# A change to a kernel

A Trainium2 kernel in raw Bass. Each change is traced through the code before it is run; then its result is given, and at the end why.

## The inputs

From the reference program:

~~~python
kernel_name = 'mk_decoder_postln_d1_seqx_r4_0fdf3f'
~~~

The reference program's inputs, by name, type and shape:

~~~text
x: float32 [8, 512, 256]
ctx_512: float32 [8, 1024, 128]
L0_attn_W_qkv: float32 [256, 3072]
L0_attn_RF: float32 [16, 64, 64]
L0_attn_W_out: float32 [1024, 256]
L0_attn_b_out: float32 [256]
L0_xattn_Wk: float32 [256, 256]
L0_xattn_bk: float32 [256]
L0_xattn_Wq: float32 [256, 256]
L0_xattn_bq: float32 [256]
L0_xattn_Wv: float32 [256, 256]
L0_xattn_bv: float32 [256]
L0_xattn_Wck: float32 [128, 256]
L0_xattn_bck: float32 [256]
L0_xattn_Wcq: float32 [256, 256]
L0_xattn_bcq: float32 [256]
L0_xattn_Wcv: float32 [128, 256]
L0_xattn_bcv: float32 [256]
L0_xattn_Wp: float32 [256, 256]
L0_xattn_bp: float32 [256]
L0_ffn_gate_w: float32 [8, 256]
L0_ffn_gate_b: float32 [8]
L0_ffn_w1: float32 [8, 1024, 256]
L0_ffn_b1: float32 [8, 1024]
L0_ffn_w2: float32 [8, 256, 1024]
L0_ffn_b2: float32 [8, 256]
~~~

## The kernel

This version passes the check below. Parts that the changes do not touch are left out, as marked.

~~~python
import numpy as np
import concourse.bass as bass
from concourse import mybir
from contextlib import ExitStack
F32 = mybir.dt.float32
F32R = mybir.dt.float32r
BF16 = mybir.dt.bfloat16
I32 = mybir.dt.int32
U32 = mybir.dt.uint32
ALU = mybir.AluOpType
ACT = mybir.ActivationFunctionType
AX = mybir.AxisListType
P = 128
B, T, C = 8, 512, 256
NT = T // P
KC = C // P
# ... lines 17 to 24 left out
E, HID = 8, 1024
NHC = HID // P
LN_EPS = 1e-5
STAB = 1e-6
SCALE = float(1.0 / np.sqrt(XD))
# ... lines 30 to 36 left out
JOBS = [("kf2", "D"), ("kf3", "D"), ("g0", "A"), ("ksum", "D"), ("norm", "D"),
# ... lines 38 to 43 left out
NQF = 4
NJ = len(JOBS)
JN = {name: n for n, (name, _) in enumerate(JOBS)}
ACT_AT = {name: sum(w in "AB" for _, w in JOBS[:n + 1]) for n, (name, w) in enumerate(JOBS)}
DVE_AT = {name: sum(w in "DB" for _, w in JOBS[:n + 1]) for n, (name, w) in enumerate(JOBS)}
N_ACT, N_DVE = ACT_AT["gate"], DVE_AT["gate"]
STAGED = {"kc0": (0, 0, ("qc1", "q1")), "kc1": (1, 0, ("q0", "k1")), "qc0": (0, 0, ("kc0",)), "q0": (1, 0, ("kc1",)),
          "k0": (0, T, ("kc0",)), "qc1": (0, 0, ("qc0",)), "q1": (0, T, ("k0",)), "k1": (1, T, ("kc1",))}
LAST_STAGED = ("q0", "qc1", "q1", "k1")
ST = {n: 16 * (2 if n[0] == "q" else 1) for n in STAGED}
HB = 2
PAIRS = XH // HB
SLOTS = 5
EARLY = 2
SLOT_LOADS = [sum(p % SLOTS == i for p in range(PAIRS)) for i in range(SLOTS)]
BANK = 512
MAX_SELF = [[(3, 0)], [(2, 0), (0, 384)], [(1, 0)]]
EXP_SELF = [[(0, 0)], [(1, 0), (3, 384)], [(2, 0)]]
NSELF = len(EXP_SELF)
NU = NSELF + NTC
E_COLS = [512, 512, 256] + [BANK] * NTC
NMU = 2 * NT + len(MAX_SELF)
MBANKS = 3
MAXES = NMU * HB
ERING = 4
AHEAD = 6
ROW_AFTER = 4
LAG = 2
def heads_order():
    maxima = []
    for p in range(PAIRS):
        maxima += [("max", p, m) for m in range(MAXES)]
    for p in range(PAIRS):
        at = maxima.index(("max", p, MAXES - 1)) + 1 + (ROW_AFTER if p + 1 < PAIRS else 0)
        maxima.insert(at, ("row", p, 0))
    first = maxima.index(("row", 0, 0)) + 1 + (AHEAD - ROW_AFTER)
    order, maxima = maxima[:first], maxima[first:]
    for p in range(PAIRS):
        for n in range(NU):
            order.append(("exp", p, n))
            if n == LAG + 1 and p:
                order.append(("turn", p - 1, 0))
            some = HB + (n == NU - 1)
            order += maxima[:some]
            maxima = maxima[some:]
            if n >= LAG or p:
                order.append(("weigh", *divmod(p * NU + n - LAG, NU)))
            if n == LAG - 1 and p:
                order.append(("keep", p - 1, 0))
    assert not maxima
    return order + [("weigh", PAIRS - 1, NU - LAG + n) for n in range(LAG)] + [("keep", PAIRS - 1, 0), ("turn", PAIRS - 1, 0)]
ORDER = heads_order()
RING = [e for e in ORDER if e[0] in ("max", "row", "turn")]
RING_AT = {e: n for n, e in enumerate(RING)}
# ... lines 98 to 104 stand in the diff
MAXT = B * T // TILE
# ... lines 106 to 112 stand in the diff
            tri_d, iota_d, number_d, out, nb=B):
    x2d = nc.dram_tensor("x2d", [B * T, C], F32, kind="Internal").ap()
    xs = nc.dram_tensor("xs", [NTILE, TILE, CR], F32, kind="Internal").ap()
    with nc.sbuf_tensor("onehot", [P, B * NT, E], F32) as onehot:
        attentions(nc, x, xT, ctxT, wqkT, wv_l, rf, w_out, b_out, wk, bk, wq, bq, wv, bv, wck, bck,
                   wcq, bcq, wcv, bcv, wp, bp, gate_wT, gate_b, ident_d, mask_qk, mask_kq, sel_d, fold_d,
                   onehot, x2d.rearrange("(b t) c -> b t c", b=B), xs, nb)
        experts(nc, onehot, x2d, xs, w1T, b1p, w2T, b2, ident_d, tri_d, iota_d, number_d, out)
def attentions(nc, x, xT, ctxT, wqkT, wv_l, rf, w_out, b_out, wk, bk, wq, bq, wv, bv, wck, bck,
               wcq, bcq, wcv, bcv, wp, bp, gate_wT, gate_b, ident_d, mask_qk, mask_kq, sel_d, fold_d,
               onehot, x2d, xs, nb):
    scr_k = {name: nc.dram_tensor(f"scr_{name}", [PAIRS, HB, XD, 2, w], F32, kind="Internal").ap()
             for name, w in (("k", T), ("kc", TC_))}
    scr_q = {name: nc.dram_tensor(f"scr_{name}", [PAIRS, HB, XD, 2, 2, T], F32, kind="Internal").ap()
             for name in ("q", "qc")}
    ctx = ExitStack()
    with ctx:
        def sb(name, shape, dt=F32):
            return ctx.enter_context(nc.sbuf_tensor(name, shape, dt))
        def sem(name):
            return ctx.enter_context(nc.semaphore(name))
        ident = sb("ident", [P, P])
        iden2 = sb("iden2", [P, 2, P], BF16)
        mqk2 = sb("mqk2", [P, 2, P], BF16)
        sel = sb("sel", [P, NPAIR, P], F32R)
        lowrow = sb("lowrow", [P, 1])
        rowno = sb("rowno", [P, 1], I32)
        rowin = sb("rowin", [P, 1], I32)
        onescol = sb("onescol", [P, 1])
        wqf = sb("wqf", [P, KC, LR])
        wkf = sb("wkf", [P, KC, LR])
        wvl = sb("wvl", [P, KC, LR])
        wo = sb("wo", [P, NPAIR, C])
        wq_s = sb("wq_s", [P, KC, C])
        wk_s = sb("wk_s", [P, KC, C])
        wcq_s = sb("wcq_s", [P, KC, C])
        wv_s = sb("wv_s", [P, KC, C])
        wp_s = sb("wp_s", [P, KC, C])
        wck_s = sb("wck_s", [P, C])
        wcv_s = sb("wcv_s", [P, C])
        gw_s = sb("gw_s", [P, KC, E])
        bias_c = sb("bias_c", [P, 4, KC])
        bo_bc = sb("bo_bc", [P, C])
        bp_bc = sb("bp_bc", [P, C])
        bv_bc = sb("bv_bc", [P, C])
        bcv_bc = sb("bcv_bc", [P, C])
        gb_bc = sb("gb_bc", [P, E])
        rank8 = sb("rank8", [P, E])
        x_s = sb("x_s", [P, NT, C])
        xT_s = sb("xT_s", [P, KC, T])
        ctxT_s = sb("ctxT_s", [P, TC_])
        with nc.sbuf_tensor("big_a", [P, NPAIR * T], F32) as big_a, \
                nc.sbuf_tensor("big_b", [P, NT * LR], F32) as big_b, \
                nc.sbuf_tensor("big_c", [P, NTC * XH * ZW], F32) as big_c:
# ... lines 167 to 175 left out
        g_s = big_c[:, 0:KC * LR].rearrange("p (k r) -> p k r", k=KC)
        m_s = big_c[:, KC * LR:KC * LR + NPAIR * C].rearrange("p (j c) -> p j c", j=NPAIR)
# ... lines 178 to 192 left out
        with nc.sbuf_tensor("x1T", [P, KC, T], F32) as x1T:
# ... lines 194 to 209 left out
        lg = sb("lg", [P, NT, E])
        lmax = sb("lmax", [P, NT])
        lw = sb("lw", [P, NT, E])
# ... lines 213 to 231 left out
        s_ln = sem("s_ln")
# ... lines 233 to 244 left out
        s_past = sem("s_past")
# ... lines 246 to 248 left out
        s_pace = sem("s_pace")
# ... lines 250 to 257 left out
        blank = x1[:].rearrange("p i c -> p (i c)")[:, 0:BLANKS * CR]
        NZ = NTILE * TILE // (P * BLANKS)
        assert NZ * P * BLANKS == NTILE * TILE
        @block.sync
        def _(sp):
# ... lines 263 to 292 left out
            for dst, src in ((bo_bc, b_out), (bp_bc, bp), (bv_bc, bv), (bcv_bc, bcv), (gb_bc, gate_b)):
                const(dst[:], src.rearrange("(a c) -> a c", a=1).broadcast_to([P, dst.shape[1]]))
# ... lines 295 to 301 left out
            for n in range(NZ):
                sp.dma_start(xs_flat[:, n * BLANKS * CR:(n + 1) * BLANKS * CR], blank).then_inc(s_blank, 16)
# ... lines 304 to 316 left out
            def stored(b, names):
                for n in names:
                    sp.wait_ge(s_st[n], cur(b, ST[n], ST[n]))
                    sp.sem_inc(s_pace, 1)
            def free_slot(b, p):
                if p >= SLOTS:
                    sp.wait_ge(s_sc, cur(b, NEXP, (p - SLOTS + 1) * NU))
                    sp.sem_inc(s_pace, 1)
                if p == SLOTS - 1:
                    sp.wait_ge(s_tile, cur(b, NJ, JN["v"] + 1))
                    sp.sem_inc(s_pace, 1)
            def load_keys(name, p, at, done):
                src = scr_k[name][p].rearrange("a r w t -> (a r w) t")
                rows, cols = src.shape
                sp.dma_start(hk[p % SLOTS][:, at:at + cols].bitcast(F32),
                             src.unsqueeze(1).broadcast_to([rows, 2, cols])).then_inc(done, 16)
# ... lines 333 to 342 left out
            with sp.Fori(0, nb) as b:
# ... lines 344 to 350 left out
                sp.sem_inc(s_pace, 1)
# ... lines 352 to 359 left out
                sp.sem_inc(s_pace, 1)
                following = sp.snap((b + 1) % nb)
                for p in range(EARLY, PAIRS):
# ... lines 363 to 369 left out
                    if p == PAIRS // 2 - 1:
                        sp.wait_ge(s_xb, cur(b, 2, 1))
                        sp.sem_inc(s_pace, 1)
                        sp.wait_ge(s_tile, cur(b, NJ, JN["v"] + 1))
                        sp.sem_inc(s_pace, 1)
                        load_x(following)
                sp.wait_ge(s_ln, cur(b, 2, 2))
                sp.sem_inc(s_pace, 1)
# ... lines 378 to 382 left out
        def _(pool):
# ... lines 384 to 386 left out
            nc.gpsimd.iota(rowno[:], [[0, 1]], base=0, channel_multiplier=1).then_inc(s_rows, 1)
# ... lines 388 to 390 left out
            with pool.Fori(0, nb) as b:
                pool.wait_ge(s_x, (b + 1) * 48)
                pool.wait_ge(s_dve, cur(b, N_DVE, DVE_AT["proj1"] - N_DVE))
                for i in range(NT):
                    last = nc.gpsimd.tensor_tensor(xb[:, i, :], x_s[:, i, :], bo_bc[:], ALU.add)
                last.then_inc(s_xb, 1)
                pool.wait_ge(s_dve, cur(b, N_DVE, DVE_AT["kf1"] - N_DVE))
                nc.gpsimd.tensor_tensor(psum01, phik[:, 0, :], phik[:, 1, :], ALU.add).then_inc(s_psum, 1)
                pool.wait_ge(s_dve, cur(b, N_DVE, DVE_AT["kf3"]))
                nc.gpsimd.tensor_tensor(psum23, phik[:, 2, :], phik[:, 3, :], ALU.add).then_inc(s_psum, 1)
                pool.wait_ge(s_psum, cur(b, 3, 2))
                nc.gpsimd.tensor_tensor(psum01, psum01, psum23, ALU.add).then_inc(s_psum, 1)
                pool.wait_ge(s_tile, cur(b, NJ, JN["attn1"] + 1))
                pool.sem_inc(s_past, 1)
                nc.gpsimd.memset(vca[:, :, :, XD:ZW], 1.0).then_inc(s_vone, 1)
                pool.wait_ge(s_ln, cur(b, 2, 1))
                for i in range(NT):
                    last = nc.gpsimd.tensor_tensor(xb[:, i, :], x1[:, i, :], bp_bc[:], ALU.add)
                last.then_inc(s_xb, 1)
                for p in range(PAIRS):
                    for n in range(NSELF):
                        k = p * NU + n
                        pool.wait_ge(s_exp, cur(b, NEXP, k + 1))
                        pool.sem_inc(s_past, 1)
# ... lines 415 to 420 left out
        def _(pe):
            mm, tr = nc.tensor.matmul, nc.tensor.transpose
# ... lines 423 to 428 left out
            for n in range(4):
                q, c = n // 2, n % 2
                for j in range(NPAIR):
                    last = mm(ps[n][:, j * P:(j + 1) * P], wqkT_s[:, q * NPAIR + j, c * P:(c + 1) * P],
                              rfbd[:, j, :], start=True, stop=True)
                last.then_inc(s_wprod, 1)
            def job(b, name, fill, act=None, dve=None):
# ... lines 436 to 438 left out
                former, who = JOBS[prev]
                a = [ACT_AT[former] - back * N_ACT] if who == "A" else []
                d = [DVE_AT[former] - back * N_DVE] if who != "A" else []
# ... lines 442 to 448 left out
            def ring_slot(b, entry):
                n = RING_AT[entry]
                if n >= MBANKS:
                    kind, p, _ = former = RING[n - MBANKS]
                    if kind == "row":
                        pe.wait_ge(s_mrow, cur(b, PAIRS, p + 1))
                    else:
                        pe.wait_ge(s_red, cur(b, NRED, RED_AT[former]))
                return mbank[n % MBANKS]
            def max_unit(b, p, m):
# ... lines 459 to 465 left out
                if n >= 2 * NT:
                    for t, col in MAX_SELF[n - 2 * NT]:
                        w = (t + 1) * P
                        mm(pb[:, col:col + w], hq[i][at, t * P:(t + 1) * P], hk[i][at, 0:w], start=True, stop=False)
                        for half in range(2):
                            last = mm(pb[:, col + w - P:col + w], iden2[at, half, :], mqk2[at, half, :],
                                      start=False, stop=half == 1)
                else:
                    t, half = divmod(n, 2)
                    last = mm(pb, hq[i][at, T + t * P:T + (t + 1) * P],
# ... lines 476 to 483 left out
            def exp_scores(b, p, n):
# ... lines 485 to 491 left out
                neg = [minus[at, w:w + 1].broadcast_to([HROW, P]) for at in rows]
                if n < NSELF:
                    for j, col in EXP_SELF[n]:
                        w = T - j * P
                        for a, at in enumerate(rows):
                            mm(pb[a][:, col:col + w], hk[i][at, j * P:(j + 1) * P], hq[i][at, j * P:T],
                               start=True, stop=False)
                        for a, at in enumerate(rows):
                            last = mm(pb[a][:, col:col + w], neg[a], mrow[p % 2][at, j * P:T], start=False, stop=True)
                else:
                    j = n - NSELF
                    for a, at in enumerate(rows):
                        mm(pb[a], hk[i][at, T + j * P:T + (j + 1) * P], hq[i][at, T:2 * T], start=True, stop=False)
                    for a, at in enumerate(rows):
                        last = mm(pb[a], neg[a], mrow[p % 2][at, :], start=False, stop=True)
                last.then_inc(s_sc, 1)
            def weigh(b, p, n):
# ... lines 509 to 518 left out
                for j, col in (EXP_SELF[n] if own else [(n - NSELF, 0)]):
                    first = j if own else 0
                    for f in range(2):
# ... lines 522 to 524 left out
                        for a in range(HB):
# ... lines 526 to 530 left out
                            last = mm(z[row:row + ZW, (2 - len(tiles)) * P:2 * P], (va if own else vca)[:, j, p * HB + a, :], weights,
# ... lines 532 to 541 left out
            def qfeat(i):
                def fill(t):
                    for a in range(2):
                        j = 2 * i + a
                        for c in range(KC):
                            last = mm(t[:, a * T:(a + 1) * T], wqf[:, c, j * P:(j + 1) * P],
                                      xT_s[:, c, :], start=c == 0, stop=c == KC - 1)
                    return last
                return fill
            def kfeat(i):
                def fill(t):
                    for half in range(2):
                        for c in range(KC):
                            last = mm(t[:, half * 512:(half + 1) * 512], xT_s[:, c, i * P:(i + 1) * P],
                                      wkf[:, c, half * 512:(half + 1) * 512], start=c == 0, stop=c == KC - 1)
# ... lines 557 to 573 left out
            with pe.Fori(0, nb) as b:
                for i in range(2, NT):
                    job(b, f"kf{i}", kfeat(i))
                def gprod(m):
                    def fill(t):
                        for half in range(2):
                            for i in range(NT):
                                last = mm(t[:, half * 512:(half + 1) * 512], x_s[:, i, m * P:(m + 1) * P],
# ... lines 582 to 585 left out
                def fsum(t):
                    for j in range(NPAIR):
                        last = mm(t[:, j:j + 1], psum01[:, j * P:(j + 1) * P], onescol[:], start=True, stop=True)
# ... lines 589 to 591 left out
                def normprod(t):
                    for j in range(NPAIR):
                        q = j % NQ * QUAD
                        last = mm(t[q:q + QUAD, 0:T], ksbd[:, j * QUAD:(j + 1) * QUAD], phiq[:, j, :],
# ... lines 596 to 600 left out
                def kvprod(t):
                    for j in range(NPAIR):
                        for c in range(KC):
                            last = mm(t[:, j * P:(j + 1) * P], wvl[:, c, j * P:(j + 1) * P],
                                      g_s[:, c, j * P:(j + 1) * P], start=c == 0, stop=c == KC - 1)
                    return last
                def kcprod(m):
                    def fill(t):
                        for half in range(2):
                            last = mm(t[:, half * 512:(half + 1) * 512], wck_s[:, m * P:(m + 1) * P],
# ... lines 611 to 615 left out
                def mprod(k):
                    def fill(t):
                        for a in range(4):
                            j = 4 * k + a
                            last = mm(t[:, a * C:(a + 1) * C], kvbd[:, j, :], wo[:, j, :], start=True, stop=True)
                        return last
                    return fill
                def spread(k):
                    def fill(t):
                        for a in range(2):
                            last = mm(t[:, a * T:(a + 1) * T], sel[:, 2 * k + a, :], rT[:], start=True, stop=True)
# ... lines 627 to 634 left out
                def attn(half):
                    def fill(t):
                        for a in range(2):
                            i = 2 * half + a
                            for j in range(NPAIR):
                                last = mm(t[:, a * C:(a + 1) * C], phiq[:, j, i * P:(i + 1) * P], m_s[:, j, :],
# ... lines 641 to 645 left out
                def vcprod(k):
                    def fill(t):
                        for a in range(4):
                            last = mm(t[:, a * C:(a + 1) * C], ctxT_s[:, (4 * k + a) * P:(4 * k + a + 1) * P],
# ... lines 650 to 655 left out
                def turn(src):
                    def fill(t):
                        for c in range(KC):
# ... lines 659 to 662 left out
                pe.wait_ge(s_ln, cur(b, 2, 1))
                job(b, "x1T", turn(x1))
                def proj(w, m):
                    def fill(t):
                        for c in range(KC):
                            last = mm(t[:, 0:T], w[:, c, m * P:(m + 1) * P], x1T[:, c, :],
                                      start=c == 0, stop=c == KC - 1)
                        return last
                    return fill
                def rows(src, w, tiles=range(NT)):
                    def fill(t):
                        for n, i in enumerate(tiles):
                            for c in range(KC):
                                last = mm(t[:, n * C:(n + 1) * C], src[:, c, i * P:(i + 1) * P], w[:, c, :],
                                          start=c == 0, stop=c == KC - 1)
# ... lines 678 to 704 left out
                pe.wait_ge(s_ln, cur(b, 2, 2))
                job(b, "x2T", turn(x1))
                job(b, "kf1", kfeat(1))
                def gate(t):
                    for i in range(NT):
                        for c in range(KC):
                            last = mm(t[:, i * E:(i + 1) * E], x1T[:, c, i * P:(i + 1) * P], gw_s[:, c, :],
                                      start=c == 0, stop=c == KC - 1)
# ... lines 713 to 715 left out
        def _(act):
# ... lines 717 to 720 left out
            def relu_q(i, t):
                nc.scalar.activation(phiq[:, 2 * i:2 * i + 2, :], t[:].rearrange("p (a t) -> p a t", a=2),
                                     ACT.Relu).then_inc(s_act, 1)
# ... lines 724 to 728 left out
            with act.Fori(0, nb) as b:
# ... lines 730 to 733 left out
                nc.scalar.activation(g_s[:, 0, :], t[:], ACT.Copy).then_inc(s_act, 1)
                def high_part(name, bias_n, m, w):
# ... lines 736 to 739 left out
                    nc.scalar.activation(stage[:, stg, 0, at:at + w], t[:, 0:w], ACT.Identity,
                                         bias=bias_c[:, bias_n, m:m + 1]).then_inc(s_act, 1)
# ... lines 742 to 745 left out
                nc.scalar.activation(kvbd[0:LD, :, 0:LD], tv[0:LD, :, 0:LD], ACT.Copy)
                nc.scalar.activation(kvbd[LD:P, :, LD:P], tv[LD:P, :, LD:P], ACT.Copy).then_inc(s_act, 1)
                for k in range(2):
                    t = full(f"m{k}")
                    nc.scalar.activation(m_s[:, 4 * k:4 * k + 4, :], t[:].rearrange("p (a c) -> p a c", a=4),
                                         ACT.Copy).then_inc(s_act, 1)
                high_part("kc1", 1, 1, TC_)
                t = full("x1T")
                nc.scalar.activation(x1T[:], t[:].rearrange("p (c t) -> p c t", c=KC), ACT.Copy).then_inc(s_act, 1)
# ... lines 755 to 758 left out
                def maxima_rows(p):
# ... lines 760 to 763 left out
                    nc.scalar.activation(mrow[p % 2][:], mbank[n % MBANKS], ACT.Copy).then_inc(s_mrow, 1)
# ... lines 765 to 771 left out
                def keep(p):
# ... lines 773 to 775 left out
                    nc.scalar.activation(zk[:].rearrange("p w t -> p (w t)"), zbank, ACT.Copy).then_inc(s_keep, 1)
# ... lines 777 to 784 left out
                nc.scalar.activation(yT_s, t[:].rearrange("p (c t) -> p c t", c=KC), ACT.Copy).then_inc(s_act, 1)
# ... lines 786 to 788 left out
                nc.scalar.activation(x1T[:], t[:].rearrange("p (c t) -> p c t", c=KC), ACT.Copy).then_inc(s_act, 1)
        @block.vector
        def _(dve):
# ... lines 792 to 795 left out
            dve.sem_inc(s_ln, 2)
# ... lines 797 to 808 left out
            for e in range(E):
                v.memset(rank8[:, e:e + 1], float(E - e))
            v.memset(zk[:], 0.0).then_inc(s_setup, 1)
            dve.wait_ge(s_setup, 1)
            for n in range(BLANKS):
                last = v.memset(blank[:, n * CR + C:(n + 1) * CR], NOBODY)
            last.then_inc(s_setup, 1)
            for n, w in enumerate((wqf, wkf)):
                for c in range(KC):
# ... lines 818 to 840 left out
            with dve.Fori(0, nb) as b:
                def step(ins):
                    steps[0] += 1
                    ins.then_inc(s_dstep, 1)
                    dve.wait_ge(s_dstep, b * NSTEP + steps[0])
# ... lines 846 to 859 left out
                step(v.tensor_scalar(den[:], t[:, 0:T], STAB, None, ALU.add))
                step(v.reciprocal(den[:], den[:]))
                step(v.tensor_copy(rhi[:], den[:]))
                v.scalar_tensor_tensor(rT[:], rhi[:].bitcast(F32), lowrow[:, 0:1], den[:], ALU.mult, ALU.add).then_inc(s_dve, 1)
                t = full("g1")
                v.tensor_copy(g_s[:, 1, :], t[:]).then_inc(s_dve, 1)
                def low_part(name, bias_n, m, w):
# ... lines 867 to 869 left out
                    for c in range(0, w, 512):
                        last = v.scalar_tensor_tensor(stage[:, stg, 1, at + c:at + c + 512], t[:, c:c + 512],
                                                      bias_c[:, bias_n, m:m + 1],
                                                      stage[:, stg, 0, at + c:at + c + 512].bitcast(F32), ALU.add, ALU.subtract)
# ... lines 874 to 879 left out
                def residual(name, half):
                    t = full(name)
                    i = slice(2 * half, 2 * half + 2)
                    v.tensor_tensor(r_s[:, i, :], t[:, 0:2 * C].rearrange("p (i c) -> p i c", i=2), xb[:, i, :],
                                    ALU.add).then_inc(s_dve, 1)
# ... lines 885 to 887 left out
                    step(last)
                def layer_norm():
                    layer_norm_steps(v, step, r_s, x1, stats, mv, nwt, nwi, s_ln)
# ... lines 891 to 896 left out
                for k in range(2):
                    t = full(f"vc{k}")
                    for a in range(4):
                        last = v.tensor_tensor(vca[:, 4 * k + a, :, 0:XD],
                                               t[:, a * C:(a + 1) * C].rearrange("p (h d) -> p h d", h=XH),
                                               bcv_bc[:].rearrange("p (h d) -> p h d", h=XH), ALU.add)
# ... lines 903 to 909 left out
                for i in range(NT):
                    last = v.tensor_tensor(va[:, i, :, 0:XD],
                                           t[:, i * C:(i + 1) * C].rearrange("p (h d) -> p h d", h=XH),
                                           bv_bc[:].rearrange("p (h d) -> p h d", h=XH), ALU.add)
# ... lines 914 to 934 left out
                def results(p):
# ... lines 936 to 938 left out
                    step(v.reciprocal(rec[:], tv[:, :, XD]))
                    v.tensor_tensor(yn[:], tv[:, :, 0:XD], rec[:].unsqueeze(2).broadcast_to([P, 2 * NT * HB, XD]),
# ... lines 941 to 943 left out
                    v.tensor_tensor(y_s[:, :, p * HB * XD:(p + 1) * HB * XD], rows[:, 0], rows[:, 1], ALU.add).then_inc(s_ys, 1)
# ... lines 945 to 959 left out
                step(v.tensor_tensor(lg[:], t[:, 0:NT * E].rearrange("p (i e) -> p i e", i=NT),
                                     gb_bc[:].unsqueeze(1).broadcast_to([P, NT, E]), ALU.add))
                step(v.reduce_max(lmax[:], lg[:], AX.X))
                step(v.tensor_tensor(lw[:], lg[:], lmax[:].unsqueeze(2).broadcast_to([P, NT, E]), ALU.is_ge))
                step(v.tensor_tensor(lw[:], lw[:], rank8[:].unsqueeze(1).broadcast_to([P, NT, E]), ALU.mult))
                step(v.reduce_max(lmax[:], lw[:], AX.X))
                v.tensor_tensor(onehot[:, bass.ds(b * NT, NT), :], lw[:],
                                lmax[:].unsqueeze(2).broadcast_to([P, NT, E]), ALU.is_equal).then_inc(s_dve, 1)
            assert steps[0] == NSTEP, steps[0]
def layer_norm_steps(v, step, src, dst, stats, mv, nwt, nwi, done, n=NT):
    even, odd = stats[:, :, 1:3], stats[:, :, 4:6]
    v.tensor_tensor(mv[:, 0:2, :].rearrange("p w i -> p i w"), even, odd, ALU.add)
    step(v.tensor_tensor(mv[:, 2, :], stats[:, :, 1], stats[:, :, 4], ALU.subtract))
    v.tensor_scalar(mv[:, 0, :], mv[:, 0, :], 0.5, None, ALU.mult)
    v.tensor_scalar(mv[:, 1, :], mv[:, 1, :], 1.0 / C, LN_EPS, ALU.mult, ALU.add)
    step(v.scalar_tensor_tensor(mv[:, 3, :], mv[:, 2, :], 0.25, mv[:, 2, :], ALU.mult, ALU.mult))
    ve = nwt[:, 0, :]
    step(v.tensor_tensor(ve, mv[:, 1, :], mv[:, 3, :], ALU.add))
    step(v.tensor_scalar(nwi[:, 0, :], ve.bitcast(I32), 1, None, ALU.logical_shift_right))
    step(v.tensor_scalar(nwi[:, 1, :], nwi[:, 0, :], -1.0, float(0x5F3759DF), ALU.mult, ALU.add))
    y0 = nwi[:, 1, :].bitcast(F32)
    for k in range(3):
        a, t2, y1 = nwt[:, 1, :], nwt[:, 2, :], nwt[:, 3 + k % 2, :]
        step(v.scalar_tensor_tensor(a, y0, -0.5, y0, ALU.mult, ALU.mult))
        step(v.tensor_tensor(t2, a, ve, ALU.mult))
        step(v.scalar_tensor_tensor(y1, t2, 1.5, y0, ALU.add, ALU.mult))
        y0 = y1
    for i in range(n):
        last = v.tensor_scalar(dst[:, i, :], src[:, i, :], mv[:, 0, i:i + 1], y0[:, i:i + 1],
                               ALU.subtract, ALU.mult)
    last.then_inc(done, 1)
def experts(nc, onehot, x2d, xs, w1T, b1p, w2T, b2, ident_d, tri_d, iota_d, number_d, out):
    ctx = ExitStack()
    with ctx:
        def sb(name, shape, dt=F32):
            return ctx.enter_context(nc.sbuf_tensor(name, shape, dt))
        def sem(name):
            return ctx.enter_context(nc.semaphore(name))
        J = B * NT
        ident = sb("e_ident", [P, P])
        tri = sb("tri", [P, P])
        ones = sb("ones", [P, P])
        iota = sb("iota", [P, J])
        number = sb("number", [P, J])
        x2s = sb("x2s", [P, J, CR])
        within = sb("within", [P, J, E])
        cnt = sb("cnt", [P, J, E])
        cum = [sb(f"cum{i}", [P, J, E]) for i in range(2)]
        big = sb("big", [P, E, MAXT])
        mt = sb("mt", [P, MAXT])
        tiles = sb("tiles", [P, E])
        st = [sb(f"st{i}", [P, E]) for i in range(2)]
        eidf = sb("eidf", [P, NTILE])
        eidc = sb("eidc", [P, NTILE, E])
        eid = sb("eid", [P, NTILE], I32)
# ... lines 1015 to 1023 stand in the diff
        xinT = [sb(f"xinT{i}", [P, KC, TILE]) for i in range(2)]
        hT = [sb(f"hT{i}", [P, NHC, TILE]) for i in range(2)]
        yr = sb("yr", [P, TH, C])
        yo = [sb(f"yo{i}", [P, TH, C]) for i in range(2)]
        stats = sb("e_stats", [P, TH, 6])
        mv = sb("e_mv", [P, 4, TH])
        nwt = sb("e_nwt", [P, 5, TH])
        nwi = sb("e_nwi", [P, 2, TH], I32)
# ... lines 1032 to 1038 stand in the diff
        s_x2 = sem("e_x2")
        s_one = sem("e_ones")
        s_cnt = sem("e_cnt")
        s_step = sem("e_step")
# ... lines 1043 to 1048 stand in the diff
        s_base = sem("e_base")
        s_h = sem("e_h")
        s_ha = sem("e_ha")
        s_y = sem("e_y")
# ... lines 1053 to 1062 stand in the diff
                sp.dma_start(dst[:], src).then_inc(s_c, 16)
# ... lines 1064 to 1078 stand in the diff
            load_rows(0, 0)
# ... lines 1080 to 1093 stand in the diff
        @block.gpsimd
        def _(pool):
            pool.wait_ge(s_x2, 16 * B)
            pool.wait_ge(s_route, 1)
            xs_rows = xs.rearrange("t r c -> (t r) c")
            for j in range(J):
                nc.gpsimd.indirect_dma_start(
# ... lines 1101 to 1113 stand in the diff
                pool.wait_ge(s_ln, tt * 2 + (i + 1))
                pool.sem_inc(s_past, 1)
                for n in range(TH):
# ... lines 1117 to 1138 stand in the diff
                for k in range(KC):
                    for n in range(TH):
                        last = tr(px[:, k * TILE + n * P:k * TILE + (n + 1) * P], xin[i][:, n, k * P:(k + 1) * P], ident[:])
# ... lines 1142 to 1157 stand in the diff
                    pe.wait_ge(s_in[1 - i], tt * IN_DMA + (i + 1) * IN_DMA)
# ... lines 1159 to 1168 stand in the diff
                for i in range(2):
                    tile(tt, i)
            tile(NTILE // 2, 0, False)
        @block.scalar
# ... lines 1173 to 1188 stand in the diff
                    copy_turned(1 - i)
            with act.Fori(0, NTILE // 2) as tt:
                for i in range(2):
                    tile(tt, i)
            tile(NTILE // 2, 0, False)
        @block.vector
        def _(dve):
            v = nc.vector
            steps = [0]
            def step(ins):
                steps[0] += 1
                ins.then_inc(s_step, 1)
                dve.wait_ge(s_step, steps[0])
            v.memset(ones[:], 1.0).then_inc(s_one, 1)
            dve.wait_ge(s_c, 64)
# ... lines 1204 to 1211 stand in the diff
                v.tensor_copy(dst[:, 0:k, :], src[:, 0:k, :])
                step(v.tensor_tensor(dst[:, k:J, :], src[:, k:J, :], src[:, 0:J - k, :], ALU.add))
                src, k, n = dst, 2 * k, n + 1
            total, other = src, cum[n % 2]
            step(v.tensor_tensor(big[:], mt[:].unsqueeze(1).broadcast_to([P, E, MAXT]),
                                 total[:, J - 1, :].unsqueeze(2).broadcast_to([P, E, MAXT]), ALU.is_lt))
            step(v.reduce_sum(tiles[:], big[:], AX.X))
            step(v.memset(st[0][:, 0:1], 0.0))
            step(v.tensor_copy(st[0][:, 1:E], tiles[:, 0:E - 1]))
            src, k, n = st[0], 1, 1
            while k < E:
                dst = st[n % 2]
                v.tensor_copy(dst[:, 0:k], src[:, 0:k])
                step(v.tensor_tensor(dst[:, k:E], src[:, k:E], src[:, 0:E - k], ALU.add))
                src, k, n = dst, 2 * k, n + 1
            first, firstrow = src, st[n % 2]
            step(v.tensor_scalar(firstrow[:], first[:], float(TILE), None, ALU.mult))
            step(v.tensor_tensor(other[:], total[:], cnt[:], ALU.subtract))
            step(v.tensor_tensor(other[:], other[:], within[:], ALU.add))
            step(v.tensor_tensor(other[:], other[:], firstrow[:].unsqueeze(1).broadcast_to([P, J, E]), ALU.add))
# ... lines 1232 to 1238 stand in the diff
            dve.sem_inc(s_yr, 2)
            routed = steps[0]
            steps[0] = 0
            dve.wait_ge(s_route, 2)
            def tile(tt, i):
                def tile_step(ins):
                    steps[0] += 1
                    ins.then_inc(s_step, 1)
                    dve.wait_ge(s_step, tt * E_STEPS + (routed + steps[0]))
                dve.wait_ge(s_y, tt * 2 + (i + 2))
                dve.wait_ge(s_base, tt * 2 + (i + 2))
                v.tensor_tensor(yr[:], py[i][:, :, 0:C], base[i][:], ALU.add).then_inc(s_yr, 1)
                dve.wait_ge(s_yr, tt * 2 + (i + 3))
# ... lines 1252 to 1258 stand in the diff
                for i in range(2):
                    tile(tt, i)
            assert steps[0] == E_STEPS, steps[0]
            steps[0] = 0
            tile(NTILE // 2, 0)
_ORDER = ("x xT ctxT wqkT wv_l rf w_out b_out wk bk wq bq wv bv wck bck wcq bcq wcv bcv wp bp "
          "gate_wT gate_b w1T b1p w2T b2 ident mask_qk mask_kq sel fold tri iota number").split()
def kernel(**inputs):
    from concourse import bacc as _bacc
    from concourse.bass_utils import run_bass_kernel_spmd as _run
    d = {k: np.asarray(v) for k, v in inputs.items()}
    c = np.ascontiguousarray
    w_qkv = d["L0_attn_W_qkv"]
    a = {
        "x": d["x"], "xT": c(d["x"].transpose(0, 2, 1)), "ctxT": c(d["ctx_512"].transpose(0, 2, 1)),
        "wqkT": c(w_qkv[:, :2 * LR].T), "wv_l": c(w_qkv[:, 2 * LR:]), "rf": d["L0_attn_RF"],
        "w_out": d["L0_attn_W_out"], "b_out": d["L0_attn_b_out"],
        "gate_wT": c(d["L0_ffn_gate_w"].T), "gate_b": d["L0_ffn_gate_b"],
        "w1T": c(d["L0_ffn_w1"].transpose(0, 2, 1)),
        "b1p": c(d["L0_ffn_b1"].reshape(E, NHC, P).transpose(0, 2, 1)),
        "w2T": c(d["L0_ffn_w2"].transpose(0, 2, 1)), "b2": d["L0_ffn_b2"],
    }
    for n in ("k", "q", "v", "ck", "cq", "cv", "p"):
        a["w" + n], a["b" + n] = d["L0_xattn_W" + n], d["L0_xattn_b" + n]
    at = np.arange(P)
    a["ident"] = np.eye(P, dtype=np.float32)
    a["mask_qk"] = np.where(at[None, :] <= at[:, None], 0, NEG).astype(np.float32)
    a["mask_kq"] = np.where(at[:, None] <= at[None, :], 0, NEG).astype(np.float32)
    a["sel"] = np.zeros((3 * LH, NPAIR, P), np.float32)
    for h in range(LH):
        a["sel"][[h, 2 * LH + h], h // 2, h % 2 * LD:(h % 2 + 1) * LD] = 1
    a["fold"] = np.zeros((P, P), np.float32)
    for q in range(HG):
        for d in range(VW):
            a["fold"][q * HP + d, q * RW + d % RW] = 1
    a["tri"] = (at[:, None] < at[None, :]).astype(np.float32)
    a["iota"] = np.ascontiguousarray(np.broadcast_to(np.arange(B * NT, dtype=np.float32), (P, B * NT)))
    a["number"] = a["iota"] * P + at[:, None].astype(np.float32)
    nc = _bacc.Bacc("TRN2", target_bir_lowering=False, num_devices=1)
    arrays, args = {}, []
    for name in _ORDER:
        arrays[f"in_{name}"] = c(a[name])
        args.append(nc.dram_tensor(f"in_{name}", a[name].shape, mybir.dt.from_np(a[name].dtype), kind="ExternalInput").ap())
    args.append(nc.dram_tensor("out_0", (B, T, C), F32, kind="ExternalOutput").ap())
    decoder(nc, *args)
    r = _run(nc, [arrays], core_ids=[0])
    return r.results[0]["out_0"]
~~~

## The check

Each version is built for the chip and then run in the instruction-level simulator with its race detector on. The run must end, and the outputs must be finite and agree with the reference within bounds. A version can fail by a data race, a semaphore race, a deadlock, NaN or inf, wrong values, a read of memory that it has not written, or a refusal by the build. The simulator fills memory that was never written with NaN and refuses most reads of bytes that still belong to an earlier tile. The race detector takes semaphore waits and drains, with what follows from them, as order. Queue order serves between TensorE's matmuls and transposes, except in the row-tile case below; on another engine it does not order a compute instruction's write after an earlier compute instruction's read, whatever the distance. It also counts as data races, when nothing orders them, two engines on one PSUM bank and 32-partition quadrant, reads included; two matmuls from different row tiles of one tiling mode into one bank and quadrant; and two Pool instructions in which different Q7 cores both read or both write the same 16 partitions, the cores being counted from each operand's start partition. A wait on an engine's compute instruction covers its earlier compute instructions. Most reads of SBUF or PSUM bytes last written under another tensor's name are refused, padding included.

## Change 1, to the kernel above

~~~diff
--- before.py
+++ after.py
@@ -98,7 +98,7 @@
 NRING, NRED = len(RING), sum(e[0] != "row" for e in RING)
 RED_AT = {e: sum(f[0] != "row" for f in RING[:n + 1]) for n, e in enumerate(RING)}
 NEXP = PAIRS * NU
-TILE = 256
+TILE = 128
 TH = TILE // P
 NTILE = (B * T + E * (TILE - 1)) // TILE
 assert NTILE % 2 == 1
@@ -106,7 +106,8 @@
 CR = C + 1
 E_STEPS = 30
 NOBODY = float(1 << 20)
-BLANKS = 2
+BLANKS = 3
+GROUP = 512 // TILE
 assert NTILE * TILE >= B * T + E * (TILE - 1) - (TILE - 1)
 def decoder(nc, x, xT, ctxT, wqkT, wv_l, rf, w_out, b_out, wk, bk, wq, bq, wv, bv, wck, bck, wcq, bcq,
             wcv, bcv, wp, bp, gate_wT, gate_b, w1T, b1p, w2T, b2, ident_d, mask_qk, mask_kq, sel_d, fold_d,
@@ -1015,9 +1016,10 @@
         slotf = sb("slotf", [P, J])
         slot = sb("slot", [P, J], U32)
         w1s = [sb(f"w1s{i}", [P, KC, HID]) for i in range(2)]
-        w2s = [sb(f"w2s{i}", [P, NHC, C]) for i in range(2)]
+        w2s = sb("w2s", [P, E * NHC * C])
         b1s = [sb(f"b1s{i}", [P, NHC]) for i in range(2)]
-        b2s = [sb(f"b2s{i}", [P, C]) for i in range(2)]
+        b2s = sb("b2s", [P, E * C])
+        upto = sb("upto", [P, NTILE])
         xin = [sb(f"xin{i}", [P, TH, CR]) for i in range(2)]
         home = [sb(f"home{i}", [P, TH], U32) for i in range(2)]
         base = [sb(f"base{i}", [P, TH, C]) for i in range(2)]
@@ -1032,7 +1034,6 @@
         px = ctx.enter_context(nc.psum_tensor("px", [P, 512], F32))
         ph = [ctx.enter_context(nc.psum_tensor(f"ph{i}", [P, 512], F32)) for i in range(2)]
         py = [ctx.enter_context(nc.psum_tensor(f"py{i}", [P, TH, 512], F32)) for i in range(2)]
-        pr = py[0]
         s_c = sem("e_const")
         s_pace = sem("e_pace")
         s_past = sem("e_past")
@@ -1043,6 +1044,7 @@
         s_route = sem("e_route")
         s_xs = sem("e_xs")
         s_w = [sem(f"e_w{i}") for i in range(2)]
+        s_w2 = sem("e_w2")
         s_in = [sem(f"e_in{i}") for i in range(2)]
         s_xt = sem("e_xt")
         s_xc = sem("e_xc")
@@ -1053,10 +1055,9 @@
         s_yr = sem("e_yr")
         s_ln = sem("e_ln")
         s_out = [sem(f"e_out{i}") for i in range(2)]
-        s_sent = sem("e_sent")
         block = ctx.enter_context(nc.Block())
-        NH2 = NHC // 2
-        W_DMA, IN_DMA = 3 * 16, 2 * 16
+        NH2 = NHC // GROUP
+        W_DMA, IN_DMA, W2_DMA = 2 * 16, 16, (E + 1) * 16
         @block.sync
         def _(sp):
             for dst, src in ((ident, ident_d), (tri, tri_d), (iota, iota_d), (number, number_d)):
@@ -1064,15 +1065,16 @@
             for n in range(B):
                 sp.dma_start(x2s[:, n * NT:(n + 1) * NT, 0:C],
                              x2d[n * T:(n + 1) * T].rearrange("(n p) c -> p n c", p=P)).then_inc(s_x2, 16)
+            sp.dma_start(b2s[:], b2.rearrange("e c -> (e c)").unsqueeze(0).broadcast_to([P, E * C])).then_inc(s_w2, 16)
+            for e in range(E):
+                sp.dma_start(w2s[:, e * NHC * C:(e + 1) * NHC * C].rearrange("p (k c) -> p k c", k=NHC),
+                             w2T[e].rearrange("(k p) c -> p k c", p=P)).then_inc(s_w2, 16)
             sp.wait_ge(s_route, 2)
             def load_weights(t, i):
                 e = sp.value_load(eid[0:1, bass.ds(t, 1)], min_val=0, max_val=E - 1)
                 sp.dma_start(w1s[i][:], w1T[bass.ds(e, 1)].rearrange("a (k p) h -> p (a k) h", p=P)).then_inc(s_w[i], 16)
-                sp.dma_start(w2s[i][:], w2T[bass.ds(e, 1)].rearrange("a (k p) c -> p (a k) c", p=P)).then_inc(s_w[i], 16)
                 sp.dma_start(b1s[i][:], b1p[bass.ds(e, 1)].rearrange("a p k -> (a p) k")).then_inc(s_w[i], 16)
             def load_rows(t, i):
-                e = sp.value_load(eid[0:1, bass.ds(t, 1)], min_val=0, max_val=E - 1)
-                sp.dma_start(b2s[i][:], b2[bass.ds(e, 1)].broadcast_to([P, C])).then_inc(s_in[i], 16)
                 sp.dma_start(xin[i][:], xs[bass.ds(t, 1)].rearrange("a (n p) c -> p (a n) c", p=P)).then_inc(s_in[i], 16)
             load_weights(0, 0)
             sp.wait_ge(s_xs, 16 * J)
@@ -1080,14 +1082,14 @@
             with sp.Fori(0, NTILE // 2) as tt:
                 for i in range(2):
                     following = tt * 2 + (i + 1)
+                    sp.wait_ge(s_h, tt * (2 * NH2) + (2 + i) * NH2)
+                    sp.sem_inc(s_pace, 1)
+                    load_weights(following, 1 - i)
                     sp.wait_ge(s_base, tt * 2 + (i + 1))
                     sp.sem_inc(s_pace, 1)
                     sp.wait_ge(s_xt, tt * 2 + (i + 1))
                     sp.sem_inc(s_pace, 1)
                     load_rows(following, 1 - i)
-                    sp.wait_ge(s_y, tt * 2 + (i + 1))
-                    sp.sem_inc(s_pace, 1)
-                    load_weights(following, 1 - i)
             for i in range(2):
                 sp.wait_ge(s_w[i], (NTILE // 2 + (i == 0)) * W_DMA)
                 sp.wait_ge(s_in[i], (NTILE // 2 + (i == 0)) * IN_DMA)
@@ -1101,13 +1103,19 @@
                     xs_rows, bass.IndirectOffsetOnAxis(slot[:, j:j + 1], 0), x2s[:, j, :], None,
                     bounds_check=NTILE * TILE - 1).then_inc(s_xs, 16)
             pool.sem_inc(s_base, 1)
-            pool.sem_inc(s_sent, 2)
+            for i in range(2):
+                pool.sem_inc(s_out[i], TH * 16)
+            pool.wait_ge(s_w2, W2_DMA)
+            pool.wait_ge(s_route, 2)
             out_rows = out.rearrange("b t c -> (b t) c")
             def tile(tt, i):
                 pool.wait_ge(s_in[i], (tt + 1) * IN_DMA)
+                e = pool.value_load(eid[0:1, bass.ds(tt * 2 + i, 1)], min_val=0, max_val=E - 1)
                 pool.wait_ge(s_yr, tt * 2 + (i + 1))
+                pool.sem_inc(s_past, 1)
+                pool.wait_ge(s_out[i], tt * (TH * 16) + TH * 16)
                 nc.gpsimd.tensor_tensor(base[i][:], xin[i][:, :, 0:C],
-                                        b2s[i][:].unsqueeze(1).broadcast_to([P, TH, C]), ALU.add)
+                                        b2s[:, bass.ds(e * C, C)].unsqueeze(1).broadcast_to([P, TH, C]), ALU.add)
                 nc.gpsimd.tensor_copy(home[i][:], xin[i][:, :, C]).then_inc(s_base, 1)
                 pool.wait_ge(s_base, tt * 2 + (i + 2))
                 pool.sem_inc(s_past, 1)
@@ -1117,22 +1125,20 @@
                     nc.gpsimd.indirect_dma_start(
                         out_rows, bass.IndirectOffsetOnAxis(home[i][:, n:n + 1], 0), yo[i][:, n, :], None,
                         bounds_check=B * T - 1, oob_is_err=False).then_inc(s_out[i], 16)
-                pool.wait_ge(s_out[i], (tt + 1) * (TH * 16))
-                pool.sem_inc(s_sent, 1)
             with pool.Fori(0, NTILE // 2) as tt:
                 for i in range(2):
                     tile(tt, i)
             tile(NTILE // 2, 0)
             for i in range(2):
-                pool.wait_ge(s_out[i], (NTILE // 2 + (i == 0)) * (TH * 16))
+                pool.wait_ge(s_out[i], (NTILE // 2 + (i == 0) + 1) * (TH * 16))
         @block.tensor
         def _(pe):
             mm, tr = nc.tensor.matmul, nc.tensor.transpose
             oh = onehot[:].rearrange("p n e -> p (n e)")
             pe.wait_ge(s_c, 64)
             pe.wait_ge(s_one, 1)
-            mm(pr[:, 0, 0:J * E], tri[:], oh, start=True, stop=True)
-            mm(pr[:, 1, 0:J * E], ones[:], oh, start=True, stop=True).then_inc(s_cnt, 1)
+            mm(py[0][:, 0, 0:J * E], tri[:], oh, start=True, stop=True)
+            mm(py[1][:, 0, 0:J * E], ones[:], oh, start=True, stop=True).then_inc(s_cnt, 1)
             pe.sem_inc(s_h, 2 * NH2)
             pe.sem_inc(s_y, 1)
             def turn(i):
@@ -1142,16 +1148,19 @@
                 last.then_inc(s_xt, 1)
             pe.wait_ge(s_in[0], IN_DMA)
             turn(0)
+            pe.wait_ge(s_w2, W2_DMA)
+            pe.wait_ge(s_route, 2)
             def tile(tt, i, more=True):
+                e = pe.value_load(eid[0:1, bass.ds(tt * 2 + i, 1)], min_val=0, max_val=E - 1)
                 pe.wait_ge(s_w[i], (tt + 1) * W_DMA)
                 pe.wait_ge(s_xc, tt * 2 + (i + 1))
                 for c in range(NH2):
                     g = i * NH2 + c
                     pe.wait_ge(s_ha, tt * (2 * NH2) + (2 * NH2 + g - 1))
-                    for a in range(2):
+                    for a in range(GROUP):
                         for k in range(KC):
                             last = mm(ph[g % 2][:, a * TILE:(a + 1) * TILE],
-                                      w1s[i][:, k, (2 * c + a) * P:(2 * c + a + 1) * P], xinT[i][:, k, :],
+                                      w1s[i][:, k, (GROUP * c + a) * P:(GROUP * c + a + 1) * P], xinT[i][:, k, :],
                                       start=k == 0, stop=k == KC - 1)
                     last.then_inc(s_h, 1)
                 if more:
@@ -1159,10 +1168,10 @@
                     turn(1 - i)
                 pe.wait_ge(s_yr, tt * 2 + (i + 1))
                 for c in range(NHC):
-                    if c % 2 == 0:
-                        pe.wait_ge(s_ha, tt * (2 * NH2) + (2 * NH2 + i * NH2 + c // 2 + 1))
+                    if c % GROUP == 0:
+                        pe.wait_ge(s_ha, tt * (2 * NH2) + (2 * NH2 + i * NH2 + c // GROUP + 1))
                     for n in range(TH):
-                        last = mm(py[i][:, n, 0:C], hT[i][:, c, n * P:(n + 1) * P], w2s[i][:, c, :],
+                        last = mm(py[i][:, n, 0:C], hT[i][:, c, n * P:(n + 1) * P], w2s[:, bass.ds(e * (NHC * C) + c * C, C)],
                                   start=c == 0, stop=c == NHC - 1)
                 last.then_inc(s_y, 1)
             with pe.Fori(0, NTILE // 2) as tt:
@@ -1173,16 +1182,16 @@
         def _(act):
             act.sem_inc(s_ha, 2 * NH2)
             def copy_turned(i):
-                nc.scalar.activation(xinT[i][:], px[:].rearrange("p (k t) -> p k t", k=KC), ACT.Copy).then_inc(s_xc, 1)
+                nc.scalar.activation(xinT[i][:], px[:, 0:KC * TILE].rearrange("p (k t) -> p k t", k=KC), ACT.Copy).then_inc(s_xc, 1)
             act.wait_ge(s_xt, 1)
             copy_turned(0)
             def tile(tt, i, more=True):
                 for c in range(NH2):
                     g = i * NH2 + c
                     act.wait_ge(s_h, tt * (2 * NH2) + (2 * NH2 + g + 1))
-                    for a in range(2):
-                        last = nc.scalar.activation(hT[i][:, 2 * c + a, :], ph[g % 2][:, a * TILE:(a + 1) * TILE],
-                                                    ACT.Relu, bias=b1s[i][:, 2 * c + a:2 * c + a + 1])
+                    for a in range(GROUP):
+                        last = nc.scalar.activation(hT[i][:, GROUP * c + a, :], ph[g % 2][:, a * TILE:(a + 1) * TILE],
+                                                    ACT.Relu, bias=b1s[i][:, GROUP * c + a:GROUP * c + a + 1])
                     last.then_inc(s_ha, 1)
                 if more:
                     act.wait_ge(s_xt, tt * 2 + (i + 2))
@@ -1204,8 +1213,8 @@
             v.tensor_copy(x2s[:, :, C], number[:])
             step(v.tensor_scalar(mt[:], iota[:, 0:MAXT], float(TILE), None, ALU.mult))
             dve.wait_ge(s_cnt, 1)
-            v.tensor_copy(within[:], pr[:, 0, 0:J * E].rearrange("p (n e) -> p n e", n=J))
-            step(v.tensor_copy(cnt[:], pr[:, 1, 0:J * E].rearrange("p (n e) -> p n e", n=J)))
+            v.tensor_copy(within[:], py[0][:, 0, 0:J * E].rearrange("p (n e) -> p n e", n=J))
+            step(v.tensor_copy(cnt[:], py[1][:, 0, 0:J * E].rearrange("p (n e) -> p n e", n=J)))
             src, k, n = cnt, 1, 0
             while k < J:
                 dst = cum[n % 2]
@@ -1232,7 +1241,9 @@
             step(v.tensor_tensor(other[:], other[:], onehot[:], ALU.mult))
             step(v.reduce_sum(slotf[:], other[:], AX.X))
             v.tensor_copy(slot[:], slotf[:]).then_inc(s_route, 1)
-            step(v.tensor_tensor(eidc[:], iota[:, 0:NTILE].unsqueeze(2).broadcast_to([P, NTILE, E]),
+            v.tensor_copy(upto[:, 0:J], iota[:])
+            step(v.tensor_scalar(upto[:, J:NTILE], iota[:, 0:NTILE - J], float(J), None, ALU.add))
+            step(v.tensor_tensor(eidc[:], upto[:].unsqueeze(2).broadcast_to([P, NTILE, E]),
                                  first[:].unsqueeze(1).broadcast_to([P, NTILE, E]), ALU.is_ge))
             step(v.reduce_sum(eidf[:], eidc[:], AX.X))
             v.tensor_scalar(eid[:], eidf[:], 1.0, None, ALU.subtract).then_inc(s_route, 1)
@@ -1252,7 +1263,7 @@
                 for n in range(TH):
                     last = v.bn_stats(stats[:, n, :], yr[:, n, :])
                 tile_step(last)
-                dve.wait_ge(s_sent, tt * 2 + (i + 1))
+                dve.wait_ge(s_out[i], tt * (TH * 16) + TH * 16)
                 layer_norm_steps(v, tile_step, yr, yo[i], stats, mv, nwt, nwi, s_ln, TH)
                 dve.wait_ge(s_ln, tt * 2 + (i + 1))
             with dve.Fori(0, NTILE // 2) as tt:
~~~

### Trace

1. The hunks, in order.
 - Constants: `TILE` 256 to 128, so `TH` = 1, `NTILE` = (4096 + 8·127)//128 = 39, `MAXT` = 32. `BLANKS` = 3, new `GROUP` = 4.
 - SBUF: `w2s` becomes one resident [P, 16384] tensor, `b2s` one [P, 2048]; new `upto` [P, 39]. `w1s` and `b1s` stay double buffered.
 - PSUM: the alias `pr` goes; `py[0]` and `py[1]` are one bank each.
 - Semaphores: new `s_w2`, `s_sent` removed, `NH2` = 2, `W_DMA` = 32, `IN_DMA` = 16, `W2_DMA` = 144.
 - SP: loads all `w2s`/`b2s` once; `load_weights` moves to the top of the iteration behind `s_h` instead of behind `s_y`.
 - Pool: `s_out[i]` gets 16 credits; `value_load` of `eid`; waits on `s_out` replace `s_sent`.
 - PE: counts into `py[0]`/`py[1]`; `value_load`; groups of four; dynamic `w2s` slice.
 - ACT: `px[:, 0:KC * TILE]`, groups of four.
 - DVE: reads of the counts, `upto`, and the wait on `s_out[i]`.

2. Constants. 39 is odd; 39·128 = 4992 ≥ 4096 + 1016 − 127 = 4985. `NZ` = 4992//384 = 13, and 13·384 = 4992. `blank` takes 3·257 = 771 columns of `x1`, which has 4·256 = 1024. The fill of its other columns lies in left-out lines. `E_STEPS`: one `bn_stats` step plus 5 + 9 in the norm is 15 per tile, 30 per trip, so the constant holds.

3. Space. `w2s` is 64 KiB per partition, `b2s` 8 KiB, `w1s` 16 KiB, `x2s` about 32 KiB, `hT` 8 KiB; the rest is a few KiB each. The total is around 140 KiB, against roughly 208 KiB usable. PSUM holds `px`, two `ph`, two `py`: five banks of eight.

4. Routing. Is `iota` too narrow for 39 tiles? It has 32 columns; `upto[:, 0:J]` copies 32 and `upto[:, J:NTILE]` adds 32.0 to `iota[:, 0:7]`, giving 32 to 38. The `step` wait on the second also covers the first, so all 39 columns are written before `eidc` reads them. `eid` lies in 0 to 7 because the first expert starts at tile 0.

5. Counts in `py`. The `mm` into `py[1]` increments `s_cnt`, and DVE reads both after it. PE's first reuse of `py[0]` waits `s_yr` ≥ 1 and of `py[1]` ≥ 2, both supplied by `dve.sem_inc(s_yr, 2)`, which follows the `step` wait over both copies. No bank conflict there.

6. Resident weights. Nine DMAs add 144 to `s_w2`; PE and Pool wait for the full 144, so no partial count is trusted. The largest slice is 7·2048 + 7·256 + 256 = 16384, exactly the width. `eid` is read after `s_route` ≥ 2 on both engines. The moving operand has 256 columns in SBUF, within the matmul's limit.

7. `s_out`. Could two kinds of increment meet one wait? The credit makes 16; the scatter of trip tt raises it to 32 + 16·tt. DVE waits 16·tt + 16 before writing `yo[i]`, and the next scatter on that semaphore needs `s_ln` from after that wait. One DMA at a time is in flight per semaphore. Pool waits the same value before rewriting `home[i]`. The final waits, 20·16 + 16 − 16 style: i = 0 has (19 + 1 + 1)·16 = 336, i = 1 has 320; 20 and 19 scatters plus the credit reach these.

8. `base[i]`. Tile k waits `s_yr` ≥ k + 1; starting from 2, tile 2 needs 3, meaning tile 0's add is done. `load_rows` for k + 1 waits `s_base` ≥ k + 1 (one credit plus tiles up to k − 1) and `s_xt` ≥ k + 1. The `xin` buffer of tile k − 1 is then free.

9. The moved `load_weights`. Its wait is `sp.wait_ge(s_h, tt * (2 * NH2) + (2 + i) * NH2)`. PE starts with `pe.sem_inc(s_h, 2 * NH2)` = 4, and each tile adds 2. For tile 0 the wait is 4, met by the credit; it loads buffers 1, unused so far. For tile 1 the wait is 6: both hidden groups of tile 0 are multiplied, so `w1s[0]` has been read. Tile 2: 8, tile 0 and 1 multiplied. As regards `w1s` the wait is sufficient.

10. What else does `load_weights` write? `sp.dma_start(b1s[i][:], ...)`. The bias is not read by PE but by ACT: `ACT.Relu, bias=b1s[i][:, GROUP * c + a:...]`. ACT begins group c only after `act.wait_ge(s_h, ... + g + 1)`: for tile 0, c = 1, that is `s_h` ≥ 6. So the very value that lets SP issue the overwrite of `b1s[0]` for tile 2 is the one that lets ACT start reading `b1s[0]` for tile 0's columns 4 to 7.

11. Does another wait order SP behind ACT? Before the load in iteration k = 1, SP has waited `s_base` ≥ 1 (the Pool credit), `s_xt` ≥ 1 (the first turn) and `s_h` ≥ 6. PE's own wait for group 1 is `s_ha` ≥ 4 + 1 − 1 = 4, the credit, so even group 0's ACT read is not implied. A middle trip: for k = 10 SP has `s_h` ≥ 24, and PE's last group of tile 9 implied ACT only up to group 17 of tile 8; both groups of tile 9 read `b1s[1]` while the new bias may land there. The removed wait, `s_y` ≥ tt·2 + i + 1, went through PE's second product, which waits `s_ha` for all groups of the tile; that path is gone.

12. Could DMA latency or queue order close it? The Trainium skill describes the engines as unsynchronized except through semaphores, so the roughly 2 µs of DMA cost is not an order. The `b1s` DMA also does not wait for the `w1s` DMA ahead of it. The write and the ACT reads stay unordered on every trip from k = 1.

13. Remaining places. `px[:, 0:256]` matches two 128-column turns per buffer. `ph` takes 4·128 = 512 columns, one bank, reused behind `s_ha`. `s_w[i]` rises only after PE passed its wait for the older weights, so no wait is met by foreign increments.

14. Weighing. The `b1s` overwrite against the Relu bias read is present on every schedule, first at the load for tile 2. Values would most likely survive it because the DMA is slow, but the detector counts it. A refusal of the dynamic operands is a lesser risk with nothing printed to support it. The forecast is a data race.

Verdict before the run: it fails with a data race (chance of passing: 5 in 100).

### Result

The version failed with a data race.

~~~text
RaceCondition: Single-core race (core 0)
WRITE(b1s0) without proper synchronization with prior op READ(b1s0) which is Activation instruction #998, but this WRITE is only synchronized with Activation instructions through #997. The current op is SDMA packets on HWDGE queue of SP (qSPDynamicHW) engines 0,1,2,3,4,5,6,7,8,9,10,11,12,13,14,15 (#479 on engine 0).
Prior Instruction I-5791 : ACT Activation wait:S[e_h]>=R[Activation_tmp_5788] out=[dt.float32@hT0_set:[[1024, 128], [1, 128]]] in=[dt.float32@ph0_set:[[512, 128], [1, 128]], dt.float32@b1s0_set:[[8, 128], [1, 1]], 1, 0] func=ActivationFunctionType.Relu 
Current Instruction I-5210 :  SP DMACopy out=[dt.float32@b1s0_set:[[8, 128], [1, 8]], R64[SP_bcreg0_lo:SP_bcreg0_hi]] in=[dt.float32@in_b1p_set:R[SP_tmp_5208][[8, 128], [1, 8]], R64[SP_bcreg0_lo:SP_bcreg0_hi]] queue=qSPDynamicHW mode=Copy oob_is_err=True cce_op=AluOpType.bypass single_packet=False ant_dge_precooked=True  update:S[e_w0]+=16
~~~

## Trying a fix

Steps 10 and 11 found this fault: the SP `DMACopy` (I-5210) writes `b1s0` on `s_h` alone while ACT's Relu (I-5791, Activation #998) reads it. Coverage ends at #997, likely `copy_turned(0)`, reached through `s_xc`. The load needs ACT's completion count, `s_ha`.

~~~diff
--- before.py
+++ after.py
@@ -1083,5 +1083,5 @@
                 for i in range(2):
                     following = tt * 2 + (i + 1)
-                    sp.wait_ge(s_h, tt * (2 * NH2) + (2 + i) * NH2)
+                    sp.wait_ge(s_ha, tt * (2 * NH2) + (2 + i) * NH2)
                     sp.sem_inc(s_pace, 1)
                     load_weights(following, 1 - i)
~~~

`s_ha` starts at 4 and gains 2 per tile, so at tile k the wait for 4 + 2k covers every Relu through tile k - 1. Each Relu group waited on `s_h`, so the `w1s` reads are covered too. Tile k - 1 needs no weights from this load, so no cycle arises. Space is unchanged. The main risk is a later fault, such as in the dynamic slices or the `s_out` counts, that this race hid. Chance of passing: 85 in 100.

The patched version stopped with an error in the simulator.

~~~text
RuntimeError: Attempt to update semaphore #172 e_out0 in software dma but it must start at 0 and instead its value is 16
~~~

### A second try, on top of the first

The first cause held: the race on `b1s0` is gone, and a fault it hid now shows. The simulator requires semaphore `e_out0` to be 0 when a software DMA first updates it, but finds 16. Change 1 set this off with `pool.sem_inc(s_out[i], TH * 16)`, one credit of 16 for each `s_out[i]`, before Pool's `indirect_dma_start` adds its own 16. The same loop credits `e_out1`, which would be refused next. A repair can leave both semaphores to the scatters and lower every wait on them by 16. Before trip tt of buffer i there are tt scatters, so DVE and Pool need `tt * (TH * 16)`. At the end, 20 scatters give 320 for `s_out[0]` and 19 give 304 for `s_out[1]`. Removing the credit still keeps the change's replacement of `s_sent`. The other printed credits are on `s_base`, `s_h`, `s_y`, `s_ha`, `s_yr` and `s_ln`, which no printed DMA updates.

~~~diff
--- before.py
+++ after.py
@@ -1104,6 +1104,4 @@
                     bounds_check=NTILE * TILE - 1).then_inc(s_xs, 16)
             pool.sem_inc(s_base, 1)
-            for i in range(2):
-                pool.sem_inc(s_out[i], TH * 16)
             pool.wait_ge(s_w2, W2_DMA)
             pool.wait_ge(s_route, 2)
@@ -1114,5 +1112,5 @@
                 pool.wait_ge(s_yr, tt * 2 + (i + 1))
                 pool.sem_inc(s_past, 1)
-                pool.wait_ge(s_out[i], tt * (TH * 16) + TH * 16)
+                pool.wait_ge(s_out[i], tt * (TH * 16))
                 nc.gpsimd.tensor_tensor(base[i][:], xin[i][:, :, 0:C],
                                         b2s[:, bass.ds(e * C, C)].unsqueeze(1).broadcast_to([P, TH, C]), ALU.add)
@@ -1131,5 +1129,5 @@
             tile(NTILE // 2, 0)
             for i in range(2):
-                pool.wait_ge(s_out[i], (NTILE // 2 + (i == 0) + 1) * (TH * 16))
+                pool.wait_ge(s_out[i], (NTILE // 2 + (i == 0)) * (TH * 16))
         @block.tensor
         def _(pe):
@@ -1264,5 +1262,5 @@
                     last = v.bn_stats(stats[:, n, :], yr[:, n, :])
                 tile_step(last)
-                dve.wait_ge(s_out[i], tt * (TH * 16) + TH * 16)
+                dve.wait_ge(s_out[i], tt * (TH * 16))
                 layer_norm_steps(v, tile_step, yr, yo[i], stats, mv, nwt, nwi, s_ln, TH)
                 dve.wait_ge(s_ln, tt * 2 + (i + 1))
~~~

Both semaphores are 0 at their first scatter, and each later wait still counts every earlier scatter of its buffer. The next scatter follows `s_ln`, which follows DVE's wait, so no uncounted increment races with it. In trip 0 the waits ask for 0 and pass at once, when `yo[i]` and `home[i]` have no earlier reader. What remains is the risk of a fault in the later tiles, which the stop at the first scatter left unrun. Chance of passing: 86 in 100.

The patched version passed the check.

The run confirms both repairs: the `s_ha` wait orders the `b1s` load, and `s_out` without its credit is accepted, though the patched version was not run on a chip. The first try's patch had got past the race but fell short of a pass. The patch cures both faults. The `w1s` load, for which `s_h` would suffice, now also waits for ACT's last Relu of the tile before. No other printed place needs mending.

## Why change 1 failed

The deciding rule is from the Trainium skill: engines are synchronized only by semaphores. `s_h` counts what PE has multiplied, which frees `w1s`; it does not count ACT's later reads of `b1s`. Before the change the same `b1s` load stood behind `s_y`, and PE's second product, which raises `s_y`, had waited `s_ha` for every group of the tile. On a chip ACT could therefore read the bias meant for two tiles later if it lagged; this was not run.

The second fault falls under another rule of the skill, which the message puts for a software DMA: a semaphore that a software DMA increments must be 0 at its first DMA use. Before the change `s_out[i]` was raised by the scatters alone, and the starting credit stood on `s_sent`, which only Pool's `sem_inc` raised. Joining the two put a credit on a DMA semaphore. No credit is needed: a wait for 0 passes in trip 0.

The trace in hindsight. The forecast of a data race was right, and steps 10 and 11 decided it: ACT reads `b1s`, and no remaining SP wait implies the `s_ha` counts of the tile whose bias is overwritten. Step 10 showed the clash for columns 4 to 7; the message fits group 0, which step 11 had included. Step 14's "Values would most likely survive it" is a guess that the runs do not settle. Step 7 recounted the waits on `s_out` but passed over the rule on a DMA semaphore's starting value, so it missed a second fault that the race hid; the first try's run showed it, and the patched version passed once the credit was gone. Step 14 called the dynamic operands a lesser risk, and they passed. Step 2 left the fill of the other `blank` columns to left-out lines.

To carry over. When a buffer reload is moved to an earlier wait, list every engine that reads each buffer in that reload, and check that the new wait counts or implies the completion of each reader's last read; here PE's count covered `w1s` but not the bias that ACT reads after it. When a wait moves to a semaphore that a software DMA raises, leave the starting credit behind and lower the counts instead.
